# A change to a kernel

A Trainium2 kernel in raw Bass. Each change is traced through the code before it is run; then its result is given, and at the end why.

## The inputs

From the reference program:

~~~python
kernel_name = 'mk_lm_tower_d1_tok_ids512_r4_09cfe0'
~~~

The reference program's inputs, by name, type and shape:

~~~text
x: int32 [16, 256]
L0_tok_W: float32 [128, 50257]
L0_tok_b: float32 [128]
L0_attn_omega: float32 [128]
L0_attn_log_gamma: float32 [128]
L0_attn_dt: float32 []
L0_attn_W_psi: float32 [256, 128]
L0_attn_b_psi: float32 [256]
L0_attn_W_phi: float32 [256, 128]
L0_attn_b_phi: float32 [256]
L0_attn_W_bs: float32 [128, 128]
L0_attn_b_bs: float32 [128]
L0_attn_W_btx: float32 [128, 128]
L0_attn_b_btx: float32 [128]
L0_attn_W_bth: float32 [128, 256]
L0_attn_b_bth: float32 [128]
L0_attn_w_gate: float32 [1, 128]
L0_attn_b_gate: float32 [1]
L0_attn_tau: float32 [1]
L0_attn_beta: float32 [1]
L0_attn_mimo_w: float32 [16, 8, 8]
L0_attn_band_idx: int32 [4, 32]
L0_ffn_Ws: float32 [128, 8]
L0_ffn_bs: float32 [8]
L0_ffn_W1: float32 [8, 128, 512]
L0_ffn_b1: float32 [8, 512]
L0_ffn_W2: float32 [8, 512, 128]
L0_ffn_b2: float32 [8, 128]
~~~

## The kernel

This version passes the check below. Parts that the changes do not touch are left out, as marked.

~~~python
from contextlib import ExitStack
import numpy as np
import concourse.bass as bass
from concourse import mybir
ALU = mybir.AluOpType
ACT = mybir.ActivationFunctionType
AX = mybir.AxisListType
F32 = mybir.dt.float32
I32 = mybir.dt.int32
BF16 = mybir.dt.bfloat16
P = 128
BATCH, SEQ, D = 16, 256, 128
T = BATCH * SEQ
TILES = T // P
GT = 4
GN = GT * P
GB = GN // SEQ
G = T // GN
BANDS = 4
BW = D // BANDS
E = 8
F = 512
FC = F // P
REGION = T + P
# ... lines 25 to 30 stand in the diff
PI_A = 6.28125
PI_B = float(np.float32(TWO_PI - PI_A))
# ... lines 33 to 36 left out
NROW = (NPROD + 2) * NSUM_W
W_PSI, W_PHI, W_BS, W_BTX, W_BTH, W_GATE, W_MIMO, W_PHIN = 0, 2, 4, 5, 6, 8, 9, 10
# ... lines 39 to 41 left out
K_ADT, K_NR, K_R, K_NBG, K_BT, K_TINV, K_BETA, K_RL, K_T = range(9)
def lm_tower(nc, ids, emb, emb_b, wcat, vecs, band, gate_ws, gate_bs, w1, b1, w2, b2, out):
    sorted_rows = nc.dram_tensor("sorted_rows", [DUMMY + P, RC], F32, kind="Internal").ap()
    out_rows = out.rearrange("b l d -> (b l) d")
    with ExitStack() as ctx:
        def sb(name, shape, dt=F32):
            return ctx.enter_context(nc.sbuf_tensor(name, shape, dt))
        def sem(name):
            return ctx.enter_context(nc.semaphore(name))
        bank = [ctx.enter_context(nc.psum_tensor(f"bank{i}", [P, 512], F32)) for i in range(8)]
# ... lines 52 to 57 stand in the diff
        gws = sb("gws", [P, E])
        gbs = sb("gbs", [P, E])
# ... lines 60 to 63 left out
        kv = sb("kv", [P, 9])
        ident = sb("ident", [P, P])
        upper = sb("upper", [P, P])
        ones = sb("ones", [P, P])
        upper16 = sb("upper16", [P, P], BF16)
        ones16 = sb("ones16", [P, P], BF16)
        iota_p = sb("iota_p", [P, 1])
        iota_t = sb("iota_t", [P, SEQ])
        tab = sb("tab", [P, 3, SEQ])
        decay = sb("decay", [P, 2 * GB, SEQ])
# ... lines 74 to 81 left out
        tokid = sb("tokid", [P, TILES])
        expb = sb("expb", [P, E])
        eights = sb("eights", [P, E])
        padrow = sb("padrow", [P, RC])
        rows_buf = sb("rows_buf", [P, SLOTS * RC])
        feat = rows_buf[:, 0:TILES * D].rearrange("p (a b) -> p a b", b=D)
        xr = rows_buf[:, :].rearrange("p (a b) -> p a b", b=RC)
        bnz = sb("bnz", [P, 2, GT, 6])
        mvz = sb("mvz", [P, 2, GT, 2])
        zs = sb("zs", [P, 4, 2, GT])
        zout = sb("zout", [P, 2, 3, GT])
        xn = sb("xn", [P, GT, D])
        xT = sb("xT", [P, 4, GN])
        rot = sb("rot", [P, 4, GN])
# ... lines 96 to 109 stand in the diff
        H = sb("H", [P, 3, 2, GN])
        hsq = sb("hsq", [P, 2, GN])
        xp = sb("xp", [P, 4, GN])
        st = sb("st", [P, GT, NPROD + 2, NSUM_W])
        turned = sb("turned", [NROW, GN])
        bt_ = sb("bnd_t", [P, 20, GT, 2, BANDS])
# ... lines 116 to 120 left out
        row = sb("row", [P, 2, GT, RC])
        bnd = sb("bnd", [P, GT, 6])
        mvd = sb("mvd", [P, GT, 2])
        ds_ = sb("ds_", [P, 4, GT])
        x2 = sb("x2", [P, GT, D])
# ... lines 126 to 133 left out
        base = sb("base", [P, 2, E])
        mp = sb("mp", [P, 8, E])
        mcmp = fir[:, 0, 0:E * TILES].rearrange("p (a b) -> p a b", b=TILES)
        mcmp2 = fir[:, 1, 0:SLOTS * E].rearrange("p (a b) -> p a b", b=E)
        mt = sb("mt", [P, 7, SLOTS])
        iota_s = sb("iota_s", [P, SLOTS])
        plan = sb("plan", [P, 2 * SLOTS + E], I32)
        hb, hg, hT = rot[:, 0:2, :], rot[:, 2:4, :], u[:, :, :]
        y2, y2T, yb, yo = (g_s[:, r, c:c + 2 * P].rearrange("p (a b) -> p a b", b=P)
                           for r in range(2) for c in (0, 2 * P))
# ... lines 144 to 158 stand in the diff
        S = {n: sem(n) for n in names}
        class Steps:
            def __init__(self, eng, name):
                self.eng, self.sem, self.n = eng, S[name], 0
            def go(self, ins):
                self.n += 1
                ins.then_inc(self.sem, 1)
            def wait(self):
                self.eng.wait_ge(self.sem, self.n)
# ... lines 168 to 170 left out
        def wait(eng, name, n):
            if n > 0:
# ... lines 173 to 185 stand in the diff
            if isinstance(i, int):
                return buf[:, i, :]
            return buf[:, bass.ds(i, 1), :].rearrange("p a b -> p (a b)")
        def expert(eng, t):
            return eng.value_load(plan[0:1, t:t + 1] if isinstance(t, int) else plan[0:1, bass.ds(t, 1)],
                                  min_val=0, max_val=E - 1)
# ... lines 192 to 206 left out
        b4 = lambda ap: ap.rearrange("p (b t) -> p b t", b=GB)
        block = ctx.enter_context(nc.Block())
        @block.sync
# ... lines 210 to 245 stand in the diff
        @block.gpsimd
        def _(pool):
# ... lines 248 to 250 left out
            def gather(g):
                for t in range(g * GT, (g + 1) * GT):
                    pool.indirect_dma_start(
                        out=feat[:, t, :], out_offset=None, in_=emb,
# ... lines 255 to 304 stand in the diff
            v4 = lambda k: bt_[:, k, :, 0, :]
            m, r, al, dens = v2(0), v2(2), B(8), v4(11)
            mB, rB = bc(m, 3, full), bc(r, 3, full)
            def bands_a(g):
# ... lines 309 to 312 left out
                v, t2 = v2(1), v2(3)
                step(ts(m, st[:, :, 0:2, BANDS], 1.0 / D, 0.0, ALU.mult, ALU.add))
                step(ts(v, st[:, :, 2:4, BANDS], 1.0 / D, 0.0, ALU.mult, ALU.add))
# ... lines 316 to 349 stand in the diff
                                (mx[:, :, 2:3], mx[:, :, 0:1], mx[:, :, 1:2])):
# ... lines 351 to 355 left out
            def bands_b(g):
# ... lines 357 to 359 left out
                tt(lns[:, 0, :], sm[:, :, 0], sm[:, :, 1], ALU.add).then_inc(S["sum4"], 1)
                pool.wait_ge(S["lnsum4"], g + 1)
                tt(e4[:, 0, :, :], e4[:, 0, :, :], bc(lns[:, 1, :], 2, [P, GT, BANDS]), ALU.subtract)\
                    .then_inc(S["log4"], 1)
# ... lines 364 to 370 stand in the diff
                if g >= 1:
                    pool.wait_ge(S["t12_turned"], g)
# ... lines 373 to 382 left out
                    ).then_inc(S[f"scattered{p}"], 16)
# ... lines 384 to 394 stand in the diff
                if 0 <= i - 4 < G:
                    scatter(i - 4)
                if 0 <= i - 2 < G:
                    bands_b(i - 2)
# ... lines 399 to 404 stand in the diff
                    pool.wait_ge(S["put_ticks"], t)
                pool.wait_ge(S["y_made"], t + 1)
                tt(tick[:, :], ones[:, 0:1], ones[:, 0:1], ALU.mult).then_inc(S["put_ticks"], 1)
# ... lines 408 to 416 left out
        @block.scalar
# ... lines 418 to 424 stand in the diff
            act.wait_ge(S["angles_made"], 1)
            A(tab[:, 0:2, :], ang[:, :, :], ACT.Sin).then_inc(S["tables_made"], 1)
            A(tab[:, 2, :], ang[:, 0, :], ACT.Sin).then_inc(S["tables_made"], 1)
            def xT_copy(g):
                act.wait_ge(S["xn_turned"], g + 1)
                wait(act, "stats_sum", g - 3)
                A(xT[:, g % 4, :], bank[6][:, :], ACT.Copy).then_inc(S["xT_made"], 1)
            def gate_exp(g):
# ... lines 433 to 438 left out
            def gate_rest(g):
# ... lines 440 to 444 left out
                A(gate[:, p, :], gate[:, p, :], ACT.Exp, scale=-1.0).then_inc(S["gate_made"], 1)
            def softplus(g, k, proj, read, used, done, x, bias):
                act.wait_ge(S[proj], g + 1)
# ... lines 448 to 457 stand in the diff
                act.wait_ge(S["sum4"], g + 1)
# ... lines 459 to 467 stand in the diff
                    wait(act, "stats_turned", i - 1)
                    A(t12T[:, :], bank[7][0:3 * BANDS, :], ACT.Copy).then_inc(S["t12_copied"], 1)
                if 0 <= i - 1 < G:
                    softplus(i - 1, 1, "bth_proj", "bth_read", "w2_made", "sp2_made", bank[6], kv[:, K_BT:K_BT + 1])
                if 0 <= i < G:
                    gate_exp(i)
# ... lines 474 to 485 stand in the diff
                    g = i - 1
# ... lines 487 to 492 stand in the diff
                    A(turned[:, :], bank[7][0:NROW, :], ACT.Copy).then_inc(S["sums_copied"], 1)
                    act.wait_ge(S["stats_turned"], g + 1)
                    wait(act, "logits4", g)
# ... lines 496 to 507 stand in the diff
                    act.wait_ge(S["hidden_turned"], t - 1)
                A(hg[:, k, :], hb[:, k, :], ACT.Gelu).then_inc(S["hidden_g"], 1)
            def hT_copy(t, k):
# ... lines 511 to 513 left out
                A(hT[:, k, :], bank[4 + k][:, :], ACT.Copy).then_inc(S["hT_made"], 1)
            pipeline(act, ((0, gelu), (-2, hT_copy)))
        @block.tensor
# ... lines 517 to 523 stand in the diff
            for r in range(2):
# ... lines 525 to 547 left out
            for i in range(G + 5):
                if 0 <= i - 3 < G:
                    pe.wait_ge(S["t12_made"], i - 2)
                    wait(pe, "stats_copied", i - 1)
                    wait(pe, "pos_made", i - 4)
                    for j in range(GT):
                        last = pe.transpose(bank[7][0:3 * BANDS, j * P:(j + 1) * P], t12[:, j, :], ident[:, :])
# ... lines 555 to 566 stand in the diff
                    wait(pe, "prod_made", i - 1)
                    for r in range(2):
                        last = mm(bank[4 + r][:, :], selT[:, r, :], t12T[:, :], start=True, stop=True)
                    last.then_inc(S["spread"], 1)
# ... lines 571 to 648 left out
            pe.wait_ge(S["plan_made"], 1)
            def x_turn(t, k):
                pe.wait_ge(S["y2_made"], t + 1)
                if not (isinstance(t, int) and t < 2):
# ... lines 653 to 662 stand in the diff
                if not (isinstance(t, int) and t < 2):
                    pe.wait_ge(S["hT_made"], t - 1)
                for c in range(FC):
# ... lines 666 to 675 stand in the diff
                last.then_inc(S["y_sum"], 1)
            pipeline(pe, ((1, x_turn), (0, up), (-2, h_turn), (-3, down)))
        @block.vector
        def _(dve):
            step = Steps(dve, "dve_steps")
# ... lines 681 to 688 stand in the diff
            step.go(tt(kc(K_BT), col(C_BBTX), col(C_BBTH), ALU.add))
# ... lines 690 to 713 left out
            for s in range(3):
# ... lines 715 to 766 stand in the diff
            def psi_turn(g):
# ... lines 768 to 774 stand in the diff
                        step.go(last)
                last.then_inc(S["psi_read"], 1)
                dve.wait_ge(S["psi_read"], g + 1)
# ... lines 778 to 784 stand in the diff
                if k == 0:
                    dve.wait_ge(S["gate_made"], g + 1)
                tt(wg[:, :], wg[:, :], gate[:, p, :], ALU.mult).then_inc(S[w_made], 1)
                dve.wait_ge(S[w_made], g + 1)
                step(tt(u[:, :, :], psi[:, p, :, :], bc(wg[:, :], 1, [P, 2, GN]), ALU.mult))
                step(dve.tensor_tensor_scan(g_s[:, :, :].rearrange("p a b -> p (a b)"),
# ... lines 791 to 811 stand in the diff
                h4 = H[:, g % 3, :, :].rearrange("p r (b t) -> p (r b) t", b=GB)
                step(stt(f4, tap(1), 4.0, tap(0), ALU.mult, ALU.add))
                if g >= 3:
                    dve.wait_ge(S["stats_sum"], g - 2)
# ... lines 816 to 826 left out
            def weigh(g):
                dve.wait_ge(S["spread"], g + 1)
                if g >= 1:
                    dve.wait_ge(S["mixed"], g)
                step.go(tt(uu[:, 0, :], H[:, g % 3, 0, :], bank[4][:, :], ALU.mult))
                tt(uu[:, 1, :], H[:, g % 3, 1, :], bank[5][:, :], ALU.mult).then_inc(S["uu_made"], 1)
# ... lines 833 to 838 stand in the diff
                step(tt(h2, tiles(feat, g), bank[2][:, :].rearrange("p (a b) -> p a b", a=GT), ALU.add))
                for j in range(GT):
                    step.go(dve.bn_stats(bnd[:, j, :], h2[:, j, :]))
                step.wait()
                for j in range(GT):
                    last = dve.bn_aggr(mvd[:, j, :], bnd[:, j, :])
                    if j < GT - 1:
# ... lines 846 to 868 stand in the diff
                first, pick, best = lt[:, 1, :, :], lt[:, 2, :, :], lt[:, 3, :, :]
                tt(lg[:, :, :], bank[7][:, 0:GT * E].rearrange("p (a b) -> p a b", a=GT),
                   bc(gbs[:, :], 1, e3), ALU.add).then_inc(S["logits_read"], 1)
# ... lines 872 to 878 left out
            def place(g):
# ... lines 880 to 890 left out
                step.go(tt(base[:, 0, :], base[:, 0, :], bank[7][:, GT * E:(GT + 1) * E], ALU.add))
# ... lines 892 to 902 stand in the diff
# ... lines 903 to 908 left out
                if 0 <= i - 4 < G:
# ... lines 910 to 926 stand in the diff
# ... lines 927 to 941 left out
            step(ts(mt[:, 4, :], iota_s[:, :], ends[:, E - 1:E], None, ALU.is_ge))
# ... lines 943 to 953 stand in the diff
# ... lines 954 to 958 left out
            def f_turned(t, k):
                dve.wait_ge(S["y2_turned"], t + 1)
                if not (isinstance(t, int) and t < 2):
# ... lines 962 to 977 stand in the diff
                stt(yo[:, k, :], yb[:, k, :], at(xr, t)[:, D + 2:D + 3], at(xr, t)[:, 0:D], ALU.mult, ALU.add)\
# ... lines 979 to 1025 left out
~~~

## The check

Each version is built for the chip and then run in the instruction-level simulator with its race detector on. The run must end, and the outputs must be finite and agree with the reference within bounds. A version can fail by a data race, a semaphore race, a deadlock, NaN or inf, wrong values, a read of memory that it has not written, or a refusal by the build. The simulator fills memory that was never written with NaN and refuses most reads of bytes that still belong to an earlier tile. The race detector takes semaphore waits and drains, with what follows from them, as order. Queue order serves between TensorE's matmuls and transposes, except in the row-tile case below; on another engine it does not order a compute instruction's write after an earlier compute instruction's read, whatever the distance. It also counts as data races, when nothing orders them, two engines on one PSUM bank and 32-partition quadrant, reads included; two matmuls from different row tiles of one tiling mode into one bank and quadrant; and two Pool instructions in which different Q7 cores both read or both write the same 16 partitions, the cores being counted from each operand's start partition. A wait on an engine's compute instruction covers its earlier compute instructions. Most reads of SBUF or PSUM bytes last written under another tensor's name are refused, padding included.

## Change 1, to the kernel above

~~~diff
--- before.py
+++ after.py
@@ -25,6 +25,7 @@
 DUMMY = E * REGION
 SLOTS = TILES + E
 RC = D + 4
+DEPTH = 4
 LN_EPS = 1e-5
 NORM_EPS2 = 1e-24
 TWO_PI = 2.0 * np.pi
@@ -52,6 +53,8 @@
         idx = sb("idx", [P, TILES], I32)
         embb = sb("embb", [P, D])
         W = sb("W", [P, NW, P])
+        bth_neg = sb("bth_neg", [P, P])
+        eps1 = sb("eps1", [P, 1])
         vec = sb("vec", [P, NC])
         bandi = sb("bandi", [P, P], I32)
         bandf = sb("bandf", [P, P])
@@ -96,14 +99,13 @@
         ang = rot[:, 0, :].rearrange("p (a t) -> p a t", a=2)
         psi = sb("psi", [P, 2, 2, GN])
         gate = sb("gate", [P, 2, GN])
-        sp_a = sb("sp_a", [P, 2, GN])
         sp_m = sb("sp_m", [P, 2, GN])
         sp_l = sb("sp_l", [P, 2, GN])
         ga = sb("ga", [P, GN])
         wg = sb("wg", [P, GN])
         u = sb("u", [P, 2, GN])
         g_s = sb("g_s", [P, 2, GN])
-        hprev = sb("hprev", [P, 2 * GB, SEQ + 1])
+        spun = sb("spun", [P, 4, GN])
         hpad = sb("hpad", [P, 2 * GB, SEQ + 2])
         fir = sb("fir", [P, 2, GN])
         rnd = fir[:, :, 0:SEQ]
@@ -144,15 +146,15 @@
         tick = sb("tick", [P, 1])
         yid = sb("yid", [P, 2, 1], I32)
         names = (
-            "idx_in embb_in setup_in weights_in gathered0 gathered1 "
-            "pads_made consts_made angles_made lgam_exp decay_log tables_made sel_made sel_turned setup_made "
-            "z_stats z_factors xn_made xn_turned xT_made "
-            "psi_proj psi_read gate_proj gate_exp gate_made bs_proj bs_read sp1_made w1_made hprev_made "
+            "idx_in embb_in vecs_in setup_in weights_in gathered0 gathered1 "
+            "pads_made iotas_made consts_made angles_made lgam_exp decay_log tables_made sel_made sel_turned setup_made "
+            "z_stats z_var z_seed z_factors xn_made h_made xn_turned xT_made "
+            "psi_proj psi_read gate_proj gate_exp gate_made bs_proj bs_read sp1_made w1_made spun_made "
             "bth_proj bth_read sp2_made w2_made H_made hsq_made phi_proj prod_made "
-            "stats_sum sums_copied stats_turned stats_copied logits4 exps4 sum4 lnsum4 log4 soft4 t12_made t12_turned t12_copied spread uu_made mixed mixed_copied mixed_turned "
-            "h2_stats x2_made x2_turned x2T_made router_logits logits_read shifted8 exps8 onehot_made "
+            "stats_sum sums_copied stats_turned stats_copied h_var h_seed a_var a_seed logits4 exps4 sum4 lnsum4 log4 soft4 t12_made t12_turned t12_copied spread uu_made mixed mixed_copied mixed_turned "
+            "h2_stats h2_seed row_made x2_made x2_turned x2T_made router_logits logits_read shifted8 exps8 onehot_made "
             "ranks_made pos_made scattered0 scattered1 "
-            "plan_made padded rows_in0 rows_in1 rows_in2 rows_in3 rows_in4 rows_in5 rows_in6 rows_in7 "
+            "pads_planned plan_made padded rows_in0 rows_in1 rows_in2 rows_in3 "
             "y2_made y2_turned y2T_made hidden hidden_b hidden_g hidden_turned hT_made y_sum y_made "
             "put0 put1 put_ticks y_steps rows_ready "
             "pool_steps act_steps dve_steps f_act_steps").split()
@@ -173,13 +175,11 @@
                 eng.wait_ge(S[name], min(n, G))
         def bc(ap, axis, shape):
             return ap.unsqueeze(axis).broadcast_to(shape)
-        def rsqrt(step, eng, y, v, t):
-            step(eng.tensor_scalar(y.bitcast(I32), v.bitcast(I32), -0.5, 1597463007.0, ALU.mult, ALU.add))
-            for _ in range(3):
-                step(eng.tensor_tensor(t, y, y, ALU.mult))
-                step(eng.tensor_tensor(t, t, v, ALU.mult))
-                step(eng.tensor_scalar(t, t, -0.5, 1.5, ALU.mult, ALU.add))
-                step(eng.tensor_tensor(y, y, t, ALU.mult))
+        def newton(step, eng, y, v, t):
+            step(eng.tensor_tensor(t, y, y, ALU.mult))
+            step(eng.tensor_tensor(t, t, v, ALU.mult))
+            step(eng.tensor_scalar(t, t, -0.5, 1.5, ALU.mult, ALU.add))
+            step(eng.tensor_tensor(y, y, t, ALU.mult))
         def tiles(buf, g):
             return buf[:, g * GT:(g + 1) * GT]
         def at(buf, i):
@@ -210,36 +210,39 @@
         def _(sp):
             sp.dma_start(idx[:, :], ids).then_inc(S["idx_in"], 16)
             sp.dma_start(embb[:, :], emb_b).then_inc(S["embb_in"], 16)
-            sp.dma_start(vec[:, :], vecs).then_inc(S["setup_in"], 16)
-            sp.dma_start(bandi[:, :], band).then_inc(S["setup_in"], 16)
+            sp.dma_start(vec[:, :], vecs).then_inc(S["vecs_in"], 16)
+            sp.dma_start(bandi[:, :], band).then_inc(S["vecs_in"], 16)
             sp.dma_start(W[:, :, :], wcat).then_inc(S["setup_in"], 16)
             sp.dma_start(gws[:, :], gate_ws).then_inc(S["setup_in"], 16)
             sp.dma_start(gbs[:, :], gate_bs).then_inc(S["setup_in"], 16)
+            for k in range(2):
+                sp.wait_ge(S[f"gathered{k}"], 16 * GT)
             sp.dma_start(w1s[:, :, :], w1).then_inc(S["weights_in"], 16)
             sp.dma_start(w2s[:, :, :], w2).then_inc(S["weights_in"], 16)
             sp.dma_start(b1s[:, :, :], b1).then_inc(S["weights_in"], 16)
             sp.dma_start(b2s[:, :, :], b2).then_inc(S["weights_in"], 16)
             sp.wait_ge(S["pads_made"], 1)
             sp.dma_start(sorted_rows[DUMMY:DUMMY + P, :], padrow[:, :]).then_inc(S["padded"], 16)
-            sp.wait_ge(S["plan_made"], 1)
+            sp.wait_ge(S["pads_planned"], 1)
             for e in range(E):
                 r = sp.value_load(plan[0:1, 2 * SLOTS + e:2 * SLOTS + e + 1], min_val=0, max_val=DUMMY - P)
                 sp.dma_start(sorted_rows[bass.ds(r, P), :], padrow[:, :]).then_inc(S["padded"], 16)
+            sp.wait_ge(S["plan_made"], 1)
             sp.wait_ge(S["padded"], 16 * (E + 1))
             for k in range(2):
                 sp.wait_ge(S[f"scattered{k}"], 16 * GT * (G // 2))
             def load(t, k):
                 r = sp.value_load(plan[0:1, bass.ds(SLOTS + t, 1)], min_val=0, max_val=DUMMY)
                 sp.dma_start(at(xr, t), sorted_rows[bass.ds(r, P), :]).then_inc(S[f"rows_in{k}"], 16)
-            for k in range(8):
+            for k in range(DEPTH):
                 load(k, k)
-            with sp.Fori(8, SLOTS - 7, 8) as t:
-                for k in range(8):
-                    sp.wait_ge(S[f"rows_in{k}"], 2 * t)
+            with sp.Fori(DEPTH, SLOTS - DEPTH + 1, DEPTH) as t:
+                for k in range(DEPTH):
+                    sp.wait_ge(S[f"rows_in{k}"], (16 // DEPTH) * t)
                     sp.sem_inc(S["rows_ready"], 1)
                     load(t + k, k)
-            for k in range(8):
-                sp.wait_ge(S[f"rows_in{k}"], 2 * SLOTS)
+            for k in range(DEPTH):
+                sp.wait_ge(S[f"rows_in{k}"], 16 * (SLOTS // DEPTH))
                 sp.sem_inc(S["rows_ready"], 1)
             for k in range(2):
                 sp.wait_ge(S[f"put{k}"], 16 * SLOTS // 2)
@@ -255,50 +258,39 @@
                         in_offset=bass.IndirectOffsetOnAxis(ap=idx[:, t:t + 1], axis=0),
                     ).then_inc(S[f"gathered{g % 2}"], 16)
             gather(0)
-            step(pool.memset(padrow[:, :], 0.0))
-            pool.memset(padrow[:, D + 3:D + 4], float(T)).then_inc(S["pads_made"], 1)
             kw = dict(allow_small_or_imprecise_dtypes=True)
+            step(pool.memset(eps1[:, :], LN_EPS))
             step(pool.memset(ones[:, :], 1.0))
+            step(pool.iota(iota_p[:, :], pattern=[[0, 1]], base=0, channel_multiplier=1, **kw))
             step(pool.memset(ident[:, :], 0.0))
-            step(pool.memset(upper[:, :], 1.0))
-            step(pool.affine_select(out=ident[:, :], in_=ident[:, :], compare_op=ALU.not_equal, fill=1.0,
-                                    base=0, pattern=[[-1, P]], channel_multiplier=1))
-            step(pool.affine_select(out=upper[:, :], in_=upper[:, :], compare_op=ALU.is_gt, fill=0.0,
-                                    base=0, pattern=[[1, P]], channel_multiplier=-1))
-            step(pool.tensor_copy(upper16[:, :], upper[:, :]))
-            step(pool.tensor_copy(ones16[:, :], ones[:, :]))
-            step(pool.iota(iota_p[:, :], pattern=[[0, 1]], base=0, channel_multiplier=1, **kw))
-            step(pool.iota(iota_t[:, :], pattern=[[1, SEQ]], base=0, channel_multiplier=0, **kw))
-            step(pool.iota(iota_s[:, :], pattern=[[1, SLOTS]], base=0, channel_multiplier=0, **kw))
-            step(pool.iota(tokid[:, :], pattern=[[P, TILES]], base=0, channel_multiplier=1, **kw))
-            step(pool.iota(expb[:, :], pattern=[[REGION, E]], base=0, channel_multiplier=0, **kw))
-            step(pool.iota(eights[:, :], pattern=[[-1, E]], base=E, channel_multiplier=0, **kw))
-            step(pool.memset(hprev[:, :, :], 0.0))
-            step(pool.memset(hpad[:, :, :], 0.0))
             step(pool.memset(selz[:, :, :], 0.0))
             step(pool.memset(selw[:, :], 0.0))
             step(pool.memset(wq[:, :], 0.0))
             step(pool.memset(sel5[:, BANDS:], 1.0))
-            step(pool.memset(decay[:, :, :], 1.0))
-            step(pool.memset(decay[:, :, 0:1], 0.0))
-            pool.memset(base[:, 0, :], 0.0).then_inc(S["consts_made"], 1)
+            step(pool.affine_select(out=ident[:, :], in_=ident[:, :], compare_op=ALU.not_equal, fill=1.0,
+                                    base=0, pattern=[[-1, P]], channel_multiplier=1))
+            pool.iota(iota_t[:, :], pattern=[[1, SEQ]], base=0, channel_multiplier=0, **kw)\
+                .then_inc(S["iotas_made"], 1)
             gather(1)
+            mean = lambda g: mvz[:, g % 2, :, 0]
+            var = lambda g: mvz[:, g % 2, :, 1]
+            za, zv, zy, zt = (zs[:, k, :, :] for k in range(4))
+            def z_squares(g):
+                pool.wait_ge(S["z_stats"], g + 1)
+                step(tt(za[:, 0, :], mean(g), mean(g), ALU.mult))
+                step(tt(za[:, 0, :], za[:, 0, :], var(g), ALU.add))
+                step(ts(zv[:, 0, :], za[:, 0, :], float(D), NORM_EPS2, ALU.mult, ALU.max))
+                step(ts(zv[:, 1, :], zv[:, 0, :], LN_EPS, 0.0, ALU.mult, ALU.add))
+                tt(zv[:, 1, :], zv[:, 1, :], var(g), ALU.add).then_inc(S["z_var"], 1)
             def z_factors(g):
                 p = g % 2
-                pool.wait_ge(S["z_stats"], g + 1)
+                pool.wait_ge(S["z_seed"], g + 1)
+                newton(step, pool, zy, zv, zt)
                 if g >= 2:
-                    pool.wait_ge(S["xn_made"], g - 1)
-                mean, var = mvz[:, p, :, 0], mvz[:, p, :, 1]
-                a, v, y, t = (zs[:, k, :, :] for k in range(4))
-                step(tt(a[:, 0, :], mean, mean, ALU.mult))
-                step(tt(a[:, 0, :], a[:, 0, :], var, ALU.add))
-                step(ts(v[:, 0, :], a[:, 0, :], float(D), NORM_EPS2, ALU.mult, ALU.max))
-                step(ts(v[:, 1, :], v[:, 0, :], LN_EPS, 0.0, ALU.mult, ALU.add))
-                step(tt(v[:, 1, :], v[:, 1, :], var, ALU.add))
-                rsqrt(step, pool, y, v, t)
-                step(tt(a[:, 1, :], mean, y[:, 1, :], ALU.mult))
-                step(ts(zout[:, p, 2, :], a[:, 1, :], -1.0, 0.0, ALU.mult, ALU.add))
-                pool.tensor_copy(zout[:, p, 0:2, :], y).then_inc(S["z_factors"], 1)
+                    pool.wait_ge(S["h_made"], g - 1)
+                step(tt(za[:, 1, :], mean(g), zy[:, 1, :], ALU.mult))
+                step(ts(zout[:, p, 2, :], za[:, 1, :], -1.0, 0.0, ALU.mult, ALU.add))
+                pool.tensor_copy(zout[:, p, 0:2, :], zy).then_inc(S["z_factors"], 1)
             full = [P, GT, 2, BANDS]
             B = lambda k: bt_[:, k, :, :, :]
             v2 = lambda k: bt_[:, k, :, :, 0]
@@ -316,34 +308,37 @@
                 step(tt(t2, m, m, ALU.mult))
                 step(tt(v, v, t2, ALU.subtract))
                 step(ts(v, v, 0.0, None, ALU.max))
-                step(ts(v, v, 36.0 * LN_EPS, None, ALU.add))
-                rsqrt(step, pool, r, v, t2)
+                ts(v, v, 36.0 * LN_EPS, None, ALU.add).then_inc(S["h_var"], 1)
                 Q = B(5)
                 step(tt(Q, q, bc(bq[:, :, :], 1, full), ALU.add))
                 ta, tb = B(6), B(7)
                 step(tt(ta, Q, mB, ALU.mult))
                 step(tt(ta, x12, ta, ALU.subtract))
-                step(tt(ta, ta, rB, ALU.mult))
                 step(tt(tb[:, :, 0, :], Q[:, :, 1, :], mB[:, :, 0, :], ALU.mult))
                 step(tt(tb[:, :, 1, :], Q[:, :, 0, :], mB[:, :, 1, :], ALU.mult))
                 step(tt(tb, x34, tb, ALU.subtract))
-                step(tt(tb, tb, rB, ALU.mult))
-                step(tt(al[:, :, 0, :], ta[:, :, 0, :], ta[:, :, 1, :], ALU.add))
-                step(tt(al[:, :, 1, :], tb[:, :, 0, :], tb[:, :, 1, :], ALU.subtract))
                 d, nm = B(9), B(10)
                 step(ts(nm, mB, float(BW), 0.0, ALU.mult, ALU.add))
                 step(ts(d, s1, 2.0, 0.0, ALU.mult, ALU.add))
                 step(tt(d, d, nm, ALU.subtract))
                 step(tt(d, d, mB, ALU.mult))
                 step(tt(d, s2, d, ALU.subtract))
+                pool.wait_ge(S["h_seed"], g + 1)
+                newton(step, pool, r, v, t2)
+                step(tt(ta, ta, rB, ALU.mult))
+                step(tt(tb, tb, rB, ALU.mult))
+                step(tt(al[:, :, 0, :], ta[:, :, 0, :], ta[:, :, 1, :], ALU.add))
+                step(tt(al[:, :, 1, :], tb[:, :, 0, :], tb[:, :, 1, :], ALU.subtract))
+                sq, a2, ab, t4, vm, mx = B(12), v4(13), v4(14), v4(15), v4(16), v4(17)
+                step(tt(sq, al, al, ALU.mult))
+                step(tt(a2, sq[:, :, 0, :], sq[:, :, 1, :], ALU.add))
+                ts(vm, a2, 1e-30, None, ALU.max).then_inc(S["a_var"], 1)
                 step(tt(d, d, rB, ALU.mult))
                 step(tt(d, d, rB, ALU.mult))
                 step(tt(dens, d[:, :, 0, :], d[:, :, 1, :], ALU.add))
-                sq, a2, ab, t4, vm, mx = B(12), v4(13), v4(14), v4(15), v4(16), v4(17)
-                step(tt(sq, al, al, ALU.mult))
-                step(tt(a2, sq[:, :, 0, :], sq[:, :, 1, :], ALU.add))
-                step(ts(vm, a2, 1e-30, None, ALU.max))
-                rsqrt(step, pool, ab, vm, t4)
+                step(ts(dens, dens, kv[:, K_BETA:K_BETA + 1], None, ALU.mult))
+                pool.wait_ge(S["a_seed"], g + 1)
+                newton(step, pool, ab, vm, t4)
                 step(tt(ab, ab, a2, ALU.mult))
                 step(ts(ab, ab, kv[:, K_TINV:K_TINV + 1], None, ALU.mult))
                 for o, a, b in ((mx[:, :, 0:2], ab[:, :, 0:2], ab[:, :, 2:4]),
@@ -364,7 +359,6 @@
                 pool.wait_ge(S["soft4"], g + 1)
                 step(ts(ck, ex4, float(BANDS) / BW, None, ALU.mult))
                 step(tt(fn, al, bc(ck, 2, full), ALU.mult))
-                step(ts(dens, dens, kv[:, K_BETA:K_BETA + 1], None, ALU.mult))
                 step(tt(fn[:, :, 0, :], fn[:, :, 0, :], dens, ALU.add))
                 step(tt(fn, fn, rB, ALU.mult))
                 step(tt(mf, fn, mB, ALU.mult))
@@ -384,11 +378,29 @@
             def next_gather(g):
                 pool.wait_ge(S[f"gathered{g % 2}"], 16 * GT * (g // 2))
                 gather(g)
+            z_squares(0)
+            step(pool.memset(decay[:, :, :], 1.0))
+            pool.memset(decay[:, :, 0:1], 0.0).then_inc(S["consts_made"], 1)
             z_factors(0)
+            z_squares(1)
+            step(pool.memset(hpad[:, :, :], 0.0))
+            z_factors(1)
             next_gather(2)
-            z_factors(1)
+            step(pool.memset(upper[:, :], 1.0))
+            step(pool.affine_select(out=upper[:, :], in_=upper[:, :], compare_op=ALU.is_gt, fill=0.0,
+                                    base=0, pattern=[[1, P]], channel_multiplier=-1))
+            step(pool.tensor_copy(upper16[:, :], upper[:, :]))
+            step(pool.tensor_copy(ones16[:, :], ones[:, :]))
+            step(pool.iota(iota_s[:, :], pattern=[[1, SLOTS]], base=0, channel_multiplier=0, **kw))
+            step(pool.iota(tokid[:, :], pattern=[[P, TILES]], base=0, channel_multiplier=1, **kw))
+            step(pool.iota(expb[:, :], pattern=[[REGION, E]], base=0, channel_multiplier=0, **kw))
+            step(pool.iota(eights[:, :], pattern=[[-1, E]], base=E, channel_multiplier=0, **kw))
+            step(pool.memset(base[:, 0, :], 0.0))
+            step(pool.memset(padrow[:, :], 0.0))
+            pool.memset(padrow[:, D + 3:D + 4], float(T)).then_inc(S["pads_made"], 1)
+            z_squares(2)
+            z_factors(2)
             next_gather(3)
-            z_factors(2)
             for i in range(G + 5):
                 if 0 <= i - 2 < G:
                     bands_a(i - 2)
@@ -399,6 +411,7 @@
                 if i + 4 < G:
                     next_gather(i + 4)
                 if i + 3 < G:
+                    z_squares(i + 3)
                     z_factors(i + 3)
             def put(t, k):
                 if not (isinstance(t, int) and t == 0):
@@ -418,7 +431,41 @@
         def _(act):
             A = act.activation
             step = Steps(act, "act_steps")
-            act.wait_ge(S["setup_in"], 80)
+            def seed(v, y, asked, done, g, bias=0.0):
+                act.wait_ge(S[asked], g + 1)
+                step(A(y, v, ACT.Ln, bias=bias))
+                A(y, y, ACT.Exp, scale=-0.5).then_inc(S[done], 1)
+            def z_seed(g):
+                seed(zs[:, 1, :, :], zs[:, 2, :, :], "z_var", "z_seed", g)
+            def z_rows(g):
+                p = g % 2
+                act.wait_ge(S["z_factors"], g + 1)
+                wait(act, "xn_turned", g)
+                f = tiles(feat, g)
+                for j in range(GT):
+                    last = A(xn[:, j, :], f[:, j, :], ACT.Identity, bias=zout[:, p, 2, j:j + 1],
+                             scale=zout[:, p, 1, j:j + 1])
+                    if j < GT - 1:
+                        step.go(last)
+                last.then_inc(S["xn_made"], 1)
+                act.wait_ge(S["xn_made"], g + 1)
+                step.wait()
+                for j in range(GT):
+                    last = A(f[:, j, :], f[:, j, :], ACT.Identity, scale=zout[:, p, 0, j:j + 1])
+                    if j < GT - 1:
+                        step.go(last)
+                last.then_inc(S["h_made"], 1)
+            def x2_rows(g):
+                p = g % 2
+                act.wait_ge(S["row_made"], g + 1)
+                wait(act, "x2_turned", g)
+                for j in range(GT):
+                    last = A(x2[:, j, :], row[:, p, j, 0:D], ACT.Identity, bias=row[:, p, j, D + 1:D + 2],
+                             scale=row[:, p, j, D:D + 1])
+                    if j < GT - 1:
+                        step.go(last)
+                last.then_inc(S["x2_made"], 1)
+            act.wait_ge(S["vecs_in"], 32)
             A(kv[:, K_T:K_T + 1], vec[:, C_LGAM:C_LGAM + 1], ACT.Exp).then_inc(S["lgam_exp"], 1)
             act.wait_ge(S["decay_log"], 1)
             A(kv[:, K_R:K_R + 1], kv[:, K_RL:K_RL + 1], ACT.Exp).then_inc(S["tables_made"], 1)
@@ -448,10 +495,10 @@
                 if g >= 1:
                     act.wait_ge(S[used], g)
                 step.go(A(sp_m[:, k, :], x[:, :], ACT.Relu, bias=bias))
-                A(sp_a[:, k, :], x[:, :], ACT.Abs, bias=bias).then_inc(S[read], 1)
+                A(sp_l[:, k, :], x[:, :], ACT.Abs, bias=bias).then_inc(S[read], 1)
                 act.wait_ge(S[read], g + 1)
-                step(A(sp_a[:, k, :], sp_a[:, k, :], ACT.Exp, scale=-1.0))
-                A(sp_l[:, k, :], sp_a[:, k, :], ACT.Ln, bias=1.0).then_inc(S[done], 1)
+                step(A(sp_l[:, k, :], sp_l[:, k, :], ACT.Exp, scale=-1.0))
+                A(sp_l[:, k, :], sp_l[:, k, :], ACT.Ln, bias=1.0).then_inc(S[done], 1)
             def exps4(g):
                 act.wait_ge(S["logits4"], g + 1)
                 A(e4[:, 1, :, :], e4[:, 0, :, :], ACT.Exp).then_inc(S["exps4"], 1)
@@ -459,9 +506,16 @@
                 A(lns[:, 1, :], lns[:, 0, :], ACT.Ln).then_inc(S["lnsum4"], 1)
                 act.wait_ge(S["log4"], g + 1)
                 A(e4[:, 1, :, :], e4[:, 0, :, :], ACT.Exp).then_inc(S["soft4"], 1)
+            z_seed(0)
+            z_rows(0)
             xT_copy(0)
+            z_seed(1)
+            z_rows(1)
             xT_copy(1)
+            z_seed(2)
             for i in range(G + 5):
+                if 0 <= i - 2 < G:
+                    seed(bt_[:, 1, :, :, 0], bt_[:, 2, :, :, 0], "h_var", "h_seed", i - 2)
                 if 0 <= i - 3 < G:
                     act.wait_ge(S["t12_turned"], i - 2)
                     wait(act, "mixed", i - 3)
@@ -474,12 +528,16 @@
                 if 0 <= i - 4 < G:
                     act.wait_ge(S["shifted8"], i - 3)
                     A(ex[:, :, :], lt[:, 0, :, :], ACT.Exp).then_inc(S["exps8"], 1)
+                if 0 <= i - 2 < G:
+                    seed(bt_[:, 16, :, 0, :], bt_[:, 14, :, 0, :], "a_var", "a_seed", i - 2)
                 if 0 <= i < G:
                     gate_rest(i)
                     softplus(i, 0, "bs_proj", "bs_read", "w1_made", "sp1_made", bank[3], vec[:, C_BBS:C_BBS + 1])
                 if 0 <= i - 3 < G:
                     act.wait_ge(S["mixed"], i - 2)
                     A(ga[:, :], bank[2][:, :], ACT.Copy).then_inc(S["mixed_copied"], 1)
+                if i + 2 < G:
+                    z_rows(i + 2)
                 if 0 <= i - 2 < G:
                     exps4(i - 2)
                 if 0 <= i - 1 < G:
@@ -487,6 +545,8 @@
                     act.wait_ge(S["H_made"], g + 1)
                     wait(act, "stats_sum", g)
                     A(hsq[:, :, :], H[:, g % 3, :, :], ACT.Square).then_inc(S["hsq_made"], 1)
+                if 0 <= i - 3 < G:
+                    seed(mvd[:, :, 1], ds_[:, 1, :], "h2_stats", "h2_seed", i - 3, bias=eps1[:, :])
                 if 0 <= i - 1 < G:
                     g = i - 1
                     act.wait_ge(S["stats_sum"], g + 1)
@@ -496,12 +556,16 @@
                     A(st[:, :, :, :].rearrange("p a b c -> p (a b c)"), bank[7][:, 0:GT * NROW], ACT.Copy)\
                         .then_inc(S["stats_copied"], 1)
                 if 0 <= i - 3 < G:
+                    x2_rows(i - 3)
+                if i + 2 < G:
+                    xT_copy(i + 2)
+                if i + 3 < G:
+                    z_seed(i + 3)
+                if 0 <= i - 3 < G:
                     g = i - 3
                     act.wait_ge(S["x2_turned"], g + 1)
                     wait(act, "router_logits", g)
                     A(x2T[:, :], bank[3][:, :], ACT.Copy).then_inc(S["x2T_made"], 1)
-                if i + 2 < G:
-                    xT_copy(i + 2)
             def gelu(t, k):
                 act.wait_ge(S["hidden_b"], t + 1)
                 if not (isinstance(t, int) and t < 2):
@@ -517,7 +581,7 @@
         def _(pe):
             mm = pe.matmul
             pe.wait_ge(S["sel_made"], 1)
-            pe.wait_ge(S["setup_in"], 80)
+            pe.wait_ge(S["setup_in"], 48)
             for s in range(2):
                 pe.transpose(bank[0][0:3 * BANDS, s * P:(s + 1) * P], selz[:, s, :], ident[:, :])
             mm(bank[1][0:3 * BANDS, 0:P], selz[:, 2, :], W[:, W_MIMO, :], start=True, stop=True)
@@ -555,12 +619,12 @@
                     last.then_inc(S["t12_turned"], 1)
                 if 0 <= i - 1 < G:
                     g = i - 1
-                    pe.wait_ge(S["hprev_made"], g + 1)
                     wait(pe, "xT_made", i + 2)
                     mm(bank[6][:, :], W[:, W_BTX, :], xT[:, g % 4, :], start=True, stop=False)
-                    for r in range(2):
-                        last = mm(bank[6][:, :], W[:, W_BTH + r, :], hprev[:, r * GB:(r + 1) * GB, 0:SEQ],
-                                  start=False, stop=(r == 1))
+                    pe.wait_ge(S["spun_made"], g + 1)
+                    later = b4(bank[6][:, :])[:, :, 1:SEQ]
+                    for k, w in enumerate((W[:, W_BTH, :], bth_neg[:, :], W[:, W_BTH + 1, :], W[:, W_BTH + 1, :])):
+                        last = mm(later, w, b4(spun[:, k, :])[:, :, 0:SEQ - 1], start=False, stop=(k == 3))
                     last.then_inc(S["bth_proj"], 1)
                 if 0 <= i - 3 < G:
                     pe.wait_ge(S["t12_copied"], i - 2)
@@ -653,10 +717,10 @@
                     pe.wait_ge(S["y2T_made"], t - 1)
                 pe.transpose(bank[k][:, 0:P], y2[:, k, :], ident[:, :]).then_inc(S["y2_turned"], 1)
             def up(t, k):
+                e = expert(pe, t)
                 pe.wait_ge(S["y2T_made"], t + 1)
                 if not (isinstance(t, int) and t < 2):
                     pe.wait_ge(S["hidden_b"], t - 1)
-                e = expert(pe, t)
                 mm(bank[2 + k][:, :], y2T[:, k, :], at(w1s, e), start=True, stop=True).then_inc(S["hidden"], 1)
             def h_turn(t, k):
                 pe.wait_ge(S["hidden_g"], t + 1)
@@ -666,10 +730,10 @@
                     last = pe.transpose(bank[4 + k][:, c * P:(c + 1) * P], hg[:, k, c * P:(c + 1) * P], ident[:, :])
                 last.then_inc(S["hidden_turned"], 1)
             def down(t, k):
+                e = expert(pe, t)
                 pe.wait_ge(S["hT_made"], t + 1)
                 if not (isinstance(t, int) and t < 2):
                     pe.wait_ge(S["y_made"], t - 1)
-                e = expert(pe, t)
                 for c in range(FC):
                     w = w2s[:, bass.ds(e, 1), c * D:(c + 1) * D].rearrange("p a b -> p (a b)")
                     last = mm(bank[6 + k][:, 0:D], hT[:, k, c * P:(c + 1) * P], w, start=(c == 0), stop=(c == FC - 1))
@@ -681,8 +745,25 @@
             tt, ts, stt, cp = dve.tensor_tensor, dve.tensor_scalar, dve.scalar_tensor_tensor, dve.tensor_copy
             col = lambda c: vec[:, c:c + 1]
             kc = lambda c: kv[:, c:c + 1]
-            dve.wait_ge(S["setup_in"], 80)
-            dve.wait_ge(S["consts_made"], 1)
+            def z_stats(g):
+                p = g % 2
+                dve.wait_ge(S[f"gathered{p}"], 16 * GT * (g // 2 + 1))
+                f = tiles(feat, g)
+                step(tt(f, f, bc(embb[:, :], 1, [P, GT, D]), ALU.add))
+                if g >= 2:
+                    dve.wait_ge(S["z_factors"], g - 1)
+                for j in range(GT):
+                    step.go(dve.bn_stats(bnz[:, p, j, :], f[:, j, :]))
+                step.wait()
+                for j in range(GT):
+                    last = dve.bn_aggr(mvz[:, p, j, :], bnz[:, p, j, :])
+                    if j < GT - 1:
+                        step.go(last)
+                last.then_inc(S["z_stats"], 1)
+            dve.wait_ge(S["embb_in"], 16)
+            z_stats(0)
+            dve.wait_ge(S["vecs_in"], 32)
+            dve.wait_ge(S["iotas_made"], 1)
             step(ts(kc(K_ADT), col(C_DT), -1.0, None, ALU.mult))
             step.go(tt(kc(K_ADT), kc(K_ADT), col(C_DT), ALU.max))
             step.go(ts(kc(K_NBG), col(C_BGATE), -1.0, None, ALU.mult))
@@ -715,52 +796,23 @@
                 step.go(cp(selz[:, s, s * BANDS:(s + 1) * BANDS], sel5[:, 0:BANDS]))
             step.wait()
             cp(kc(K_T), kc(K_BT)).then_inc(S["sel_made"], 1)
+            z_stats(1)
+            dve.wait_ge(S["setup_in"], 48)
+            step.go(ts(bth_neg[:, :], W[:, W_BTH, :], -1.0, None, ALU.mult))
             dve.wait_ge(S["sel_turned"], 1)
             step.go(cp(selT[:, :, :], bank[0][0:3 * BANDS, 0:2 * P].rearrange("p (a b) -> p a b", a=2)))
             step.go(cp(mimoC[:, :], bank[1][0:3 * BANDS, 0:P]))
             step.go(cp(wq[:, NPROD * NSUM_W:], bank[2][:, 0:10]))
             step.go(cp(bq[:, :, :], bank[3][:, 0:8].rearrange("p (a b) -> p a b", a=2)))
             dve.wait_ge(S["tables_made"], 3)
+            dve.wait_ge(S["consts_made"], 1)
             step.wait()
             step(ts(decay[:, :, :], decay[:, :, :], kc(K_R), None, ALU.mult))
             cp(kc(K_T), kc(K_R)).then_inc(S["setup_made"], 1)
-            def rsqrt_v(y, v, t):
-                step(ts(y.bitcast(I32), v.bitcast(I32), -0.5, 1597463007.0, ALU.mult, ALU.add))
-                for _ in range(3):
-                    step(tt(t, y, y, ALU.mult))
-                    step(stt(t, t, -0.5, v, ALU.mult, ALU.mult))
-                    step(stt(y, t, 1.5, y, ALU.add, ALU.mult))
-            def z_stats(g):
-                p = g % 2
-                dve.wait_ge(S[f"gathered{p}"], 16 * GT * (g // 2 + 1))
-                f = tiles(feat, g)
-                step(tt(f, f, bc(embb[:, :], 1, [P, GT, D]), ALU.add))
-                if g >= 2:
-                    dve.wait_ge(S["z_factors"], g - 1)
-                for j in range(GT):
-                    step.go(dve.bn_stats(bnz[:, p, j, :], f[:, j, :]))
-                step.wait()
-                for j in range(GT):
-                    last = dve.bn_aggr(mvz[:, p, j, :], bnz[:, p, j, :])
-                    if j < GT - 1:
-                        step.go(last)
-                last.then_inc(S["z_stats"], 1)
-            def z_rows(g):
-                p = g % 2
-                dve.wait_ge(S["z_factors"], g + 1)
-                if g >= 1:
-                    dve.wait_ge(S["xn_turned"], g)
-                f = tiles(feat, g)
-                for j in range(GT):
-                    last = ts(xn[:, j, :], f[:, j, :], zout[:, p, 1, j:j + 1], zout[:, p, 2, j:j + 1],
-                              ALU.mult, ALU.add)
-                    step.go(last)
-                step.wait()
-                for j in range(GT):
-                    last = ts(f[:, j, :], f[:, j, :], zout[:, p, 0, j:j + 1], None, ALU.mult)
-                    if j < GT - 1:
-                        step.go(last)
-                last.then_inc(S["xn_made"], 1)
+            def newton_v(y, v, t):
+                step(tt(t, y, y, ALU.mult))
+                step(stt(t, t, -0.5, v, ALU.mult, ALU.mult))
+                step(stt(y, t, 1.5, y, ALU.add, ALU.mult))
             cs = lambda k: bc(tab[:, k, :], 1, [P, GB, SEQ])
             def cs2(k):
                 return bc(tab[:, k:k + 2, :], 2, [P, 2, GB, SEQ])
@@ -768,7 +820,6 @@
                 p = g % 2
                 dve.wait_ge(S["psi_proj"], g + 1)
                 step.wait()
-                wait(dve, "hprev_made", g)
                 for k, (r, c) in enumerate(((0, 0), (1, 1), (1, 0), (0, 1))):
                     last = stt(b4(rot[:, k, :]), b4(bank[r][:, :]), col(C_BPSI + r), cs(c), ALU.add, ALU.mult)
                     if k < 3:
@@ -778,7 +829,7 @@
                 step.wait()
                 step.go(tt(psi[:, p, 0, :], rot[:, 0, :], rot[:, 1, :], ALU.add))
                 step(tt(psi[:, p, 1, :], rot[:, 2, :], rot[:, 3, :], ALU.subtract))
-            def scan(g, k, made, w_made, dst, t0, turned=None):
+            def scan(g, k, made, w_made, dst):
                 p = g % 2
                 dve.wait_ge(S[made], g + 1)
                 step(tt(wg[:, :], sp_m[:, k, :], sp_l[:, k, :], ALU.add))
@@ -791,21 +842,21 @@
                                             decay[:, :, :].rearrange("p a b -> p (a b)"),
                                             u[:, :, :].rearrange("p a b -> p (a b)"), 0.0, ALU.mult, ALU.add))
                 gs = g_s[:, :, :].rearrange("p r (b t) -> p r b t", b=GB)
+                if k == 0:
+                    wait(dve, "bth_proj", g)
                 for q in range(2):
-                    step.go(tt(rot[:, 2 * q:2 * q + 2, :].rearrange("p r (b t) -> p r b t", b=GB), gs, cs2(q), ALU.mult))
-                step.wait()
-                if k == 0 and g >= 1:
-                    dve.wait_ge(S["bth_proj"], g)
-                for r in range(2):
-                    last = tt(dst[:, r * GB:(r + 1) * GB, t0:t0 + SEQ], b4(rot[:, 2 * r, :]), b4(rot[:, 2 * r + 1, :]),
-                              (ALU.subtract, ALU.add)[r])
-                    if r == 0 or k == 1:
+                    last = tt(dst[:, 2 * q:2 * q + 2, :].rearrange("p r (b t) -> p r b t", b=GB), gs, cs2(q), ALU.mult)
+                    if q == 0 or k == 1:
                         step.go(last)
                 return last
             def scout(g):
-                scan(g, 0, "sp1_made", "w1_made", hprev, 1).then_inc(S["hprev_made"], 1)
+                scan(g, 0, "sp1_made", "w1_made", spun).then_inc(S["spun_made"], 1)
             def main_scan(g):
-                scan(g, 1, "sp2_made", "w2_made", hpad, 2)
+                scan(g, 1, "sp2_made", "w2_made", rot)
+                step.wait()
+                for r in range(2):
+                    step.go(tt(hpad[:, r * GB:(r + 1) * GB, 2:2 + SEQ], b4(rot[:, 2 * r, :]), b4(rot[:, 2 * r + 1, :]),
+                               (ALU.subtract, ALU.add)[r]))
                 step.wait()
                 tap = lambda k: hpad[:, :, 2 - k:2 - k + SEQ]
                 f4 = fir[:, :, :].rearrange("p r (b t) -> p (r b) t", b=GB)
@@ -833,6 +884,7 @@
             def residual(g):
                 p = g % 2
                 dve.wait_ge(S["mixed_turned"], g + 1)
+                dve.wait_ge(S["h_made"], g + 1)
                 if g >= 2:
                     dve.wait_ge(S[f"scattered{p}"], 16 * GT * (g // 2))
                 h2 = row[:, p, :, 0:D]
@@ -846,23 +898,17 @@
                         step.go(last)
                     else:
                         last.then_inc(S["h2_stats"], 1)
+            def residual_factors(g):
+                p = g % 2
+                v, y, t = (ds_[:, k, :] for k in range(3))
                 dve.wait_ge(S["h2_stats"], g + 1)
-                v, y, t = (ds_[:, k, :] for k in range(3))
+                step.go(cp(row[:, p, :, D + 3:D + 4], tiles(tokid, g).unsqueeze(2)))
                 step(ts(v, mvd[:, :, 1], LN_EPS, None, ALU.add))
-                rsqrt_v(y, v, t)
+                dve.wait_ge(S["h2_seed"], g + 1)
+                newton_v(y, v, t)
                 step.go(cp(row[:, p, :, D:D + 1], y.unsqueeze(2)))
-                step.go(cp(row[:, p, :, D + 3:D + 4], tiles(tokid, g).unsqueeze(2)))
-                step(stt(row[:, p, :, D + 1:D + 2], mvd[:, :, 0:1], -1.0, y.unsqueeze(2), ALU.mult, ALU.mult))
-            def x2_rows(g):
-                p = g % 2
-                if g >= 1:
-                    dve.wait_ge(S["x2_turned"], g)
-                for j in range(GT):
-                    last = ts(x2[:, j, :], row[:, p, j, 0:D], row[:, p, j, D:D + 1], row[:, p, j, D + 1:D + 2],
-                              ALU.mult, ALU.add)
-                    if j < GT - 1:
-                        step.go(last)
-                last.then_inc(S["x2_made"], 1)
+                stt(row[:, p, :, D + 1:D + 2], mvd[:, :, 0:1], -1.0, y.unsqueeze(2), ALU.mult, ALU.mult)\
+                    .then_inc(S["row_made"], 1)
             def route(g):
                 dve.wait_ge(S["router_logits"], g + 1)
                 e3 = [P, GT, E]
@@ -892,11 +938,7 @@
                 step(tt(b, a, oh[:, :, :], ALU.mult))
                 step(dve.tensor_reduce(lm[:, 3, :], b, AX.X, ALU.add))
                 cp(posi[:, p, :], lm[:, 3, :]).then_inc(S["pos_made"], 1)
-            z_stats(0)
-            z_stats(1)
-            z_rows(0)
             z_stats(2)
-            z_rows(1)
             for i in range(G + 5):
                 if 0 <= i < G:
                     psi_turn(i)
@@ -910,17 +952,18 @@
                     place(i - 4)
                 if 0 <= i - 1 < G:
                     products(i - 1)
+                if 0 <= i - 3 < G:
+                    residual(i - 3)
                 if i + 3 < G:
                     z_stats(i + 3)
                 if 0 <= i - 3 < G:
-                    residual(i - 3)
-                    x2_rows(i - 3)
-                if i + 2 < G:
-                    z_rows(i + 2)
+                    residual_factors(i - 3)
                 if 0 <= i < G:
                     scout(i)
             n_e = base[:, 0, :]
             begun, ends, starts = (mp[:, k, :] for k in range(3))
+            step(tt(mp[:, 5, :], n_e, expb[:, :], ALU.add))
+            cp(plan[:, 2 * SLOTS:], mp[:, 5, :]).then_inc(S["pads_planned"], 1)
             full = [P, E, TILES]
             step.go(cp(mcmp[:, :, :], bc(n_e, 2, full)))
             step.go(ts(mp[:, 4, :], expb[:, :], 0.0, 1.0, ALU.mult, ALU.add))
@@ -943,11 +986,9 @@
             step(ts(mt[:, 5, :], mt[:, 3, :], -1.0, float(DUMMY), ALU.mult, ALU.add))
             step(tt(mt[:, 5, :], mt[:, 5, :], mt[:, 4, :], ALU.mult))
             step(tt(mt[:, 3, :], mt[:, 3, :], mt[:, 5, :], ALU.add))
-            step(tt(mp[:, 5, :], n_e, expb[:, :], ALU.add))
             step.go(cp(plan[:, 0:SLOTS], mt[:, 0, :]))
-            step.go(cp(plan[:, SLOTS:2 * SLOTS], mt[:, 3, :]))
+            cp(plan[:, SLOTS:2 * SLOTS], mt[:, 3, :]).then_inc(S["plan_made"], 1)
             step.wait()
-            cp(plan[:, 2 * SLOTS:], mp[:, 5, :]).then_inc(S["plan_made"], 1)
             dve.wait_ge(S["plan_made"], 1)
             dve.wait_ge(S["weights_in"], 64)
             def f_in(t, k):
@@ -962,16 +1003,16 @@
                     dve.wait_ge(S["hidden"], t - 1)
                 cp(y2T[:, k, :], bank[k][:, 0:P]).then_inc(S["y2T_made"], 1)
             def f_bias(t, k):
+                e = expert(dve, t)
                 dve.wait_ge(S["hidden"], t + 1)
                 if not (isinstance(t, int) and t < 2):
                     dve.wait_ge(S["hidden_g"], t - 1)
-                e = expert(dve, t)
                 tt(hb[:, k, :], bank[2 + k][:, :], at(b1s, e), ALU.add).then_inc(S["hidden_b"], 1)
             def f_out(t, k):
+                e = expert(dve, t)
                 dve.wait_ge(S["y_sum"], t + 1)
                 if not (isinstance(t, int) and t < 2):
                     dve.wait_ge(S[f"put{k}"], 8 * (t - k))
-                e = expert(dve, t)
                 tt(yb[:, k, :], bank[6 + k][:, 0:D], at(b2s, e), ALU.add).then_inc(S["y_steps"], 1)
                 cp(yid[:, k, :], at(xr, t)[:, D + 3:D + 4]).then_inc(S["y_steps"], 1)
                 dve.wait_ge(S["y_steps"], 2 * t + 2)
~~~

### Trace

1. The diff, hunk by hunk.
   - `DEPTH = 4`. New tensors `bth_neg`, `eps1`, `spun` [P,4,GN]; `sp_a` and `hprev` go.
   - Semaphores: `setup_in` is split (`vecs_in`); added are seed, variance, `h_made`, `row_made`, `iotas_made`, `pads_planned`; `spun_made` replaces `hprev_made`; `rows_in4..7` go.
   - `rsqrt` becomes a ScalarE Ln/Exp seed plus one `newton` step.
   - Sync: the `weights_in` loads wait for the gathers, pads go earlier, four row queues replace eight.
   - Pool: constants are reordered, `z_squares` is split off, `bands_a` is reordered.
   - ScalarE: takes `z_rows` and `x2_rows`, does softplus in place, and does `xT_copy` before the x2T copy.
   - TensorE: `bank[6]` sums five matmuls; expert loads are hoisted.
   - VectorE: `scan` writes `spun`, `residual` is split, the plan tail is reordered.

2. Semaphore totals. Two DMAs give `vecs_in` 32; three give `setup_in` 48. Both waits ask for the full total. Sync waits `gathered0` at 64, and `next_gather(2)` issues only after Pool waits for 64 as well, so only the first four gathers meet it. `gathered1` is alike through `next_gather(3)`.

3. Row loads. SLOTS = 40. `Fori(4, 37, 4)` runs t = 4, 8, ..., 36. At t=4 the wait is 16, one load. At t=20 it is 80, five loads. At t=36 it is 144, nine loads, and load 39 is issued last. The final wait is 160. `rows_ready` ends at 36+4 = 40. Each semaphore has one DMA in flight, as the Trainium skill's DMA page asks.

4. Are the moved constants written before use? `iotas_made` follows eps1, ones, iota_p, ident, selz, selw, wq and sel5, each stepped. `decay` is behind `consts_made`. `hpad` is memset before `z_factors(1)`; `z_stats(3)` at i=0 waits `z_factors` ≥ 2, ahead of `main_scan(0)` at i=1. The upper16 to base group precedes `z_factors(2)`; `z_stats(4)` at i=1 waits ≥ 3, ahead of `residual_factors(0)` at i=3 and `place(0)` at i=4. `padrow` is behind `pads_made`. What lines 690 to 713 read is not shown.

5. The z chain. `z_squares` writes zs[0] and zs[1]; ScalarE reads zs[1], writes zs[2]; Pool's newton waits `z_seed`. Can the seed for g+1 overwrite zs[2] while Pool copies it to `zout`? The seed waits `z_var` g+2, a later Pool instruction than that copy. `zout[:, p]` is rewritten after `h_made` ≥ g-1, which covers group g-2's reads. `mvz` is held by the `z_factors` wait in `z_stats`.

6. `z_rows`: the xn writes read f, then `act.wait_ge(S["xn_made"], g + 1)` and `step.wait()` stand before f is scaled in place. `residual` now waits `h_made`, so its read of `feat` is ordered, and the later loads into `rows_buf` follow from it through the plan.

7. Seeds in the bands. `bt_[:,1]`/`bt_[:,2]` are v and r; `bt_[:,16,:,0]`/`bt_[:,14,:,0]` are vm and ab. Floors are 36e-5 and 1e-30, so Ln is finite; exp(34.5) is about 1e15, and its square times 1e-30 stays near one. Multiplying by rB, and dens by beta, only moves. Rewriting r while `bands_b(g-1)` reads it is excluded, since `h_var` is later on Pool.

8. Softplus in place. Abs into `sp_l` comes after the wait on `used` ≥ g, and `w1_made`/`w2_made` follow VectorE's sum of `sp_m` and `sp_l`. Exp is stepped, ahead of Ln, which increments `done`.

9. `spun` algebra. `cs2(0)` gives g0·tab0 and g1·tab1; `cs2(1)` gives g0·tab1 and g1·tab2. Weights W0, -W0, W1, W1 reproduce the old subtract and add. Output columns 1:256 take inputs 0:255 per batch: 2×255 = 510 columns, inside one bank. Column 0 keeps only W_BTX, matching the old zero column. The first matmul starts over all 512 columns, so all bits are set, and the PSUM page says `last_mm` has no effect on them. `bth_neg` precedes `spun_made` on VectorE.

10. Does the scan lose a wait on `g_s`? The q=1 read increments only `spun_made`. The next scan first does `step(tt(wg...))`, whose wait is on a later VectorE instruction and covers it. Rewriting `spun` waits `bth_proj` ≥ g. The removed `hprev_made` wait in `psi_turn` guarded rot, which scout no longer touches; `main_scan` ends its rot reads with `step.wait()`.

11. The W_BTX matmul now runs ahead of the wait on scout. Can it hit `bank[6]` while softplus reads it? For i ≤ 6 `xT_made` i+2 names the previous trip's copy, later on ScalarE than that softplus. At i=7 the wait clips to 8 and no longer orders softplus(5,1). But the t12 block just before has `wait(pe, "stats_copied", i - 1)` = 6, which is ScalarE trip 6, after softplus(5,1). At i=8 it is 7, trip 7. Closed.

12. The residual chain. ScalarE reads `mvd` after `h2_stats`, and `h2_seed` precedes newton_v, hence the next bn_aggr. `row_made` follows all row columns that x2 needs. ScalarE reads `row[p]` for g; `residual(g+2)` at i=g+5 comes after `route(g)` at i=g+4, which waits `router_logits`, downstream of `x2_made`.

13. Cycles. At i, ScalarE does h_seed, ..., a_seed, z_rows(i+2), exps4, h2_seed, x2_rows, xT_copy, z_seed. Pool's `z_factors(i+2)` was in its trip i-1 and needs z_seed of ScalarE trip i-1. Its `bands_b` needs exps4, issued before that z_seed. VectorE's `z_stats(i+3)` needs only `z_factors(i+1)`. No cycle here. `xT_copy(i+2)` now stands before the x2T copy; if TensorE puts the router ahead of the xn transpose, it would lock. Those TensorE lines are left out.

14. Plan tail. `pads_planned` needs n_e, whose last add is covered by later steps in `place`. Pad rows start at n_e, disjoint from scattered rows. `plan_made` is on the last copy and covers the earlier stepped one. Hoisted expert loads still follow `plan_made` on TensorE and VectorE.

15. Space changes by -4096-4112+8192+512 plus a few bytes, about half a KiB; the total cannot be formed. Identity with per-partition scale and bias, and Ln with an `eps1` bias, are operands the ScalarE page lists.

16. Weighing: no printed line yields a fault. The riskiest new access is the early W_BTX write to `bank[6]` at i=7, closed by the `stats_copied` wait. The remaining doubt is the unseen TensorE order against the moved `xT_copy`. The forecast is that the version passes.

Verdict before the run: it passes the check (chance of passing: 75 in 100).

### Result

The version passed the check.

## Why change 1 passed

A near version deadlocked:

~~~text
DeadlockException: Deadlock detected!
simulate(): machine quiescent with 14 timeline(s) still parked — deadlock:
  Core 0: ACT waits for PE, PE waits for ACT.
  The program has branches, so an instruction said to be still to come may never run.
  Core 0: ACT is stuck at I-2025 (Activation, kernel.py:562): x2_turned (Sem169) is 0 and must be >= 1. PE I-2701 (Matmult, kernel.py:595) would add 1, but comes 4 instructions after I-2697, where PE is stuck; 7 more instructions would add to it.
  Core 0: PE is stuck at I-2697 (EventSemaphore, just before
~~~

From that version to this one:

~~~diff
--- before.py
+++ after.py
@@ -557,9 +557,4 @@
                         .then_inc(S["stats_copied"], 1)
                 if 0 <= i - 3 < G:
-                    g = i - 3
-                    act.wait_ge(S["x2_turned"], g + 1)
-                    wait(act, "router_logits", g)
-                    A(x2T[:, :], bank[3][:, :], ACT.Copy).then_inc(S["x2T_made"], 1)
-                if 0 <= i - 3 < G:
                     x2_rows(i - 3)
                 if i + 2 < G:
@@ -567,4 +562,9 @@
                 if i + 3 < G:
                     z_seed(i + 3)
+                if 0 <= i - 3 < G:
+                    g = i - 3
+                    act.wait_ge(S["x2_turned"], g + 1)
+                    wait(act, "router_logits", g)
+                    A(x2T[:, :], bank[3][:, :], ACT.Copy).then_inc(S["x2T_made"], 1)
             def gelu(t, k):
                 act.wait_ge(S["hidden_b"], t + 1)
~~~

The easiest place to break was the order of ScalarE's work at the end of a trip. `x2_rows(i - 3)` makes `x2_made`; the `x2T` copy waits `act.wait_ge(S["x2_turned"], g + 1)`, which TensorE raises after its transposes of `x2` (the message names the TensorE increment; the TensorE lines are left out). Everything TensorE needs from ScalarE before those transposes must therefore stand earlier on ScalarE's in-order queue.

The near version put the `x2T` copy straight after the stats copy, ahead of `x2_rows(i - 3)`, `xT_copy(i + 2)` and `z_seed(i + 3)`. Its message shows ScalarE at that copy with `x2_turned` 0, needing 1, while TensorE's increment comes 4 instructions after I-2697, where TensorE waits for ScalarE. The transposes consume `x2`, and `x2_rows`, its writer, stood behind the blocked copy. So TensorE was likely waiting on `x2_made`; the message is cut before it names the semaphore.

In the passing version `x2_rows(i - 3)` comes first, then `xT_copy(i + 2)` and `z_seed(i + 3)`, and the `x2T` copy last. `row_made` for `x2_rows` comes from VectorE's `residual_factors`, fed by `h2_seed`, which ScalarE issues earlier in the same trip. The rule is in the code and the message: each queue runs in order, so a wait must not precede the queue's own instruction that leads to it.

On a chip. No chip run of this version is shown, and a pass in the simulator leaves that open.

The trace in hindsight. The forecast was right. Step 13 decided it: it put `x2_rows` and `xT_copy` before the x2T copy and found no cycle, but it checked only the z and band chains and did not follow `x2_made` to `x2_turned`, the cycle the near version hit. Its doubt, "if TensorE puts the router ahead of the xn transpose, it would lock", rested on left-out lines; the run settles that no lock occurs.

Step 15's "about half a KiB" holds: -4096-4112+8192+512 is 496; per partition, `sp_a` [P, 2, GN] is 4096 bytes, `hprev` 4×257×4 = 4112, `spun` 8192, `bth_neg` 512, `eps1` 4, so 500 bytes in all. Step 13's "needs only `z_factors(i+1)`" is too narrow: `z_stats(i + 3)` also waits on `gathered{p}`, whose gathers Pool issues in its trip i-1 or earlier, and no cycle follows from that.

To carry over. When work moves onto an in-order engine queue, follow each wait there through the other engines back to this queue, and check that the instruction feeding it (here `x2_rows` before the copy that waits `x2_turned`) is issued earlier.
